# A change to a kernel

A Trainium2 kernel in Tile. Each change is traced through the code before it is run; then its result is given, and at the end why.

## The inputs

From the reference program:

~~~python
kernel_name = 'mk_conv_attn_hybrid_d2_conv_nchw256_52d0c3'
~~~

The reference program's inputs, by name, type and shape:

~~~text
x: float32 [1, 256, 48, 48]
L0_conv_Wq: float32 [256, 256]
L0_conv_bq: float32 [256]
L0_conv_Wk: float32 [256, 256]
L0_conv_bk: float32 [256]
L0_conv_Wv: float32 [256, 256]
L0_conv_bv: float32 [256]
L0_conv_Wo: float32 [256, 256]
L0_conv_bo: float32 [256]
L1_attn_W0: float32 [256, 256]
L1_attn_b0: float32 [256]
L1_attn_Ws: float32 [256, 64]
L1_attn_bs: float32 [64]
L1_attn_Wqkv: float32 [256, 768]
L1_attn_bqkv: float32 [768]
L1_attn_Wout: float32 [256, 256]
L1_attn_bout: float32 [256]
L1_ffn_Wg: float32 [256, 8]
L1_ffn_bg: float32 [8]
L1_ffn_W1: float32 [8, 256, 1024]
L1_ffn_b1: float32 [8, 1024]
L1_ffn_W2: float32 [8, 1024, 256]
L1_ffn_b2: float32 [8, 256]
~~~

## The kernel

This version passes the check below. Parts that the changes do not touch are left out, as marked.

~~~python
from contextlib import ExitStack
import concourse.bass as bass
import concourse.tile as tile
from concourse import mybir
from concourse.masks import make_identity
from concourse._compat import with_exitstack
FP = mybir.dt.float32
AF = mybir.ActivationFunctionType
ALU = mybir.AluOpType
AX = mybir.AxisListType
PSUM = bass.MemoryType.PSUM
P = 128
C = 256
NT = 2304
NTT = NT // P
NH = 4
DK = 64
NF = NH * NT
TG = 256
QB = 2 * TG
NQB = NF // QB
NPAIR = NF // (2 * P)
LOW, HIGH = 1e-12, 1e20
S = 64
H1 = 8
D1 = 32
E = 8
HID = 1024
NHC = HID // P
BIG = 1.5 * 2.0**30
NSL = (2 * NT - E) // P + E
TBLOCKS = [(t, min(512, NT - t)) for t in range(0, NT, 512)]
def bc(ap, shape):
    return ap.unsqueeze(2).to_broadcast(shape)
class InOrder:
    def __init__(self, tc, engine):
        self.tc, self.engine = tc, engine
    def __getattr__(self, name):
        def issue(*args, **kwargs):
            return self.tc.keep_in_program_order(getattr(self.engine, name)(*args, **kwargs))
        return issue
@with_exitstack
def layers(
    ctx: ExitStack,
    tc: tile.TileContext,
    bad,
# ... lines 47 to 50 left out
):
    nc = tc.nc
    x_v = x[0].rearrange("(c p) h w -> p c (h w)", p=P)
    out_v = out[0].rearrange("(c p) h w -> p c (h w)", p=P)
    const = ctx.enter_context(tc.tile_pool(name="const", bufs=1))
    pe, dve, act, pool = (InOrder(tc, e) for e in (nc.tensor, nc.vector, nc.scalar, nc.gpsimd))
    small = ctx.enter_context(tc.tile_pool(name="small", bufs=2))
    ident = const.tile([P, P], FP, name="ident")
    make_identity(nc, ident)
    ones = const.tile([P, P], FP, name="ones")
    nc.vector.memset(ones, 1.0)
    gmat = const.tile([P, 16, 8], FP, name="gmat")
    nc.gpsimd.memset(gmat, 0.125)
    nc.gpsimd.affine_select(
        out=gmat, in_=gmat, pattern=[[-8, 16], [0, 8]], compare_op=ALU.is_ge,
        fill=0.0, base=0, channel_multiplier=1,
    )
    nc.gpsimd.affine_select(
        out=gmat, in_=gmat, pattern=[[8, 16], [0, 8]], compare_op=ALU.is_ge,
        fill=0.0, base=7, channel_multiplier=-1,
    )
    mhalf = const.tile([P, NTT], FP, name="mhalf")
    nc.vector.memset(mhalf, -0.5)
    rank = const.tile([P, NTT, E], FP, name="rank")
    nc.gpsimd.iota(
        rank, pattern=[[0, NTT], [-1, E]], base=E, channel_multiplier=0,
        allow_small_or_imprecise_dtypes=True,
    )
    not_before = const.tile([P, P], FP, name="not_before")
    nc.gpsimd.memset(not_before, -1.0)
    nc.gpsimd.affine_select(
        out=not_before, in_=not_before, pattern=[[-1, P]], compare_op=ALU.is_ge,
        fill=0.0, base=0, channel_multiplier=1,
    )
    same_e = const.tile([P, E, NTT], FP, name="same_e")
    nc.vector.memset(same_e, 1.0)
    nc.vector.memset(same_e[:, :, 0:1], 0.0)
    steps = const.tile([P, P], FP, name="steps")
    nc.gpsimd.iota(
        steps, pattern=[[1, P]], base=0, channel_multiplier=0, allow_small_or_imprecise_dtypes=True
    )
    dram = ctx.enter_context(tc.tile_pool(name="dram", bufs=1, space=bass.MemoryType.DRAM))
    tn_d = dram.tile([NT + P, C], FP, name="tn_d")
    t_d = dram.tile([NT + P, C], FP, name="t_d")
    empty = const.tile([P, C], FP, name="empty")
    nc.vector.memset(empty, 0.0)
    token1 = const.tile([P, NTT], FP, name="token1")
    nc.gpsimd.iota(
        token1, pattern=[[P, NTT]], base=1, channel_multiplier=1, allow_small_or_imprecise_dtypes=True
    )
    lim = const.tile([P, NSL], FP, name="lim")
    nc.vector.tensor_scalar(lim, steps[:, 0:NSL], float(P), None, ALU.mult)
    at_big = const.tile([P, NSL], FP, name="at_big")
    nc.vector.tensor_scalar(at_big, lim, BIG, None, ALU.add)
    back = const.tile([P, P], FP, name="back")
    nc.vector.tensor_scalar(back, steps, -1.0, None, ALU.mult)
    wk = const.tile([P, 2, NTT, 2], FP, name="wk")
    for k in range(2):
        nc.vector.tensor_copy(wk[:, k, :, 0], token1)
    spare = const.tile([P, 1], FP, name="spare")
    nc.gpsimd.iota(
        spare, pattern=[[0, 1]], base=NT + 1, channel_multiplier=1, allow_small_or_imprecise_dtypes=True
    )
    stats = const.tile([P, NTT, 2], FP, name="stats")
    rstd_t = const.tile([P, NTT], FP, name="rstd_t")
    sw = const.tile([P, NTT, S], FP, name="sw")
    swT = const.tile([P, NTT // 2, P], FP, name="swT")
    ts_sum = const.tile([P, 2 * S], FP, name="ts_sum")
    sw_sum = const.tile([P, S], FP, name="sw_sum")
    t_sb = const.tile([P, NTT, C + E], FP, name="t_sb")
    t_flat = t_sb.rearrange("p i d -> p (i d)")
    layer0 = ExitStack()
    l0 = layer0.enter_context(tc.tile_pool(name="l0", bufs=1))
    x_sb = l0.tile([P, 2, NT], FP, name="x_sb")
    for c in range(2):
        for h in range(2):
            cols = slice(h * NT // 2, (h + 1) * NT // 2)
            nc.sync.dma_start(out=x_sb[:, c, cols], in_=x_v[:, c, cols])
    proj = ExitStack()
    pj = proj.enter_context(tc.tile_pool(name="proj", bufs=1))
    brow = const.tile([76, P], FP, name="brow")
    bcol = const.tile([P, 76], FP, name="bcol")
    B_Q, B_K, B_0, B_QK, B_OUT = 64, 66, 68, 70, 74
    def load_biases():
        nc.sync.dma_start(out=brow[0:64, :], in_=b1.rearrange("e (f p) -> (e f) p", p=P))
        for r, (b, n) in {64: (bq, 2), 66: (bk, 2), 68: (b0, 2), 70: (bqkv, 4), 74: (bout, 2)}.items():
            nc.sync.dma_start(
                out=brow[r : r + n, :], in_=b[0 : n * P].rearrange("(f p) -> f p", p=P)
            )
    raws = {}
    for W, name in ((Wq, "Wq"), (Wk, "Wk"), (Wv, "Wv"), (Wo, "Wo")):
        raws[name] = pj.tile([P, 2, C], FP, name=f"{name}_raw")
        if name == "Wv":
            load_biases()
        nc.sync.dma_start(out=raws[name], in_=W.rearrange("(c p) n -> p c n", p=P))
    def load_bcast(src, n, name):
        t = const.tile([P, n], FP, name=name)
        nc.sync.dma_start(out=t, in_=src.partition_broadcast(P))
        return t
    bv_bc = load_bcast(bv, C, "bv_bc")
    bo_bc = load_bcast(bo, C, "bo_bc")
    bs_bc = load_bcast(bs, S, "bs_bc")
    bg_bc = load_bcast(bg, E, "bg_bc")
    bvrow = const.tile([1, C], FP, name="bvrow")
    nc.sync.dma_start(out=bvrow, in_=bqkv[2 * C : 3 * C].unsqueeze(0))
    def load_rows(src, n, name):
        t = const.tile([P, 2, n], FP, name=name)
        nc.sync.dma_start(out=t, in_=src.rearrange("(c p) n -> p c n", p=P))
        return t
    W0_sb = load_rows(W0, C, "W0_sb")
    Ws_sb = load_rows(Ws, S, "Ws_sb")
    Wqkv_sb = load_rows(Wqkv, 3 * C, "Wqkv_sb")
    Wg_sb = load_rows(Wg, E, "Wg_sb")
    Wout_sb = const.tile([P, 2, C + E], FP, name="Wout_sb")
    for h in range(H1):
        at = ((h // 2) % 2 * 2 + h // 4) * D1
        nc.sync.dma_start(
            out=Wout_sb[at : at + D1, h % 2, 0:C], in_=Wout[h * D1 : (h + 1) * D1, :]
        )
    bout_bc = const.tile([P, C + E], FP, name="bout_bc")
    nc.sync.dma_start(out=bout_bc[:, 0:C], in_=bout.partition_broadcast(P))
    Wl = const.tile([P, 2, S + E], FP, name="Wl")
    bl_bc = const.tile([P, S], FP, name="bl_bc")
    cs_bc = const.tile([P, E], FP, name="cs_bc")
    nc.sync.dma_start(out=tn_d[NT : NT + P, :], in_=empty)
    nc.sync.dma_start(out=t_d[NT : NT + P, :], in_=empty)
    def rsqrt(dst, var, eps, n):
        ve = small.tile([P, n], FP, name="ve", tag="ve")
        nc.vector.tensor_scalar(ve, var, eps, None, ALU.add)
        nc.gpsimd.tensor_tensor(dst, ve, mhalf[:, 0:n], ALU.pow)
    kk = l0.tile([P, 2, NT], FP, name="kk")
    q2 = l0.tile([P, NF], FP, name="q2")
    v_sb = l0.tile([P, NTT, C], FP, name="v_sb")
    WoT = l0.tile([P, 2, C], FP, name="WoT")
    with proj, tc.tile_pool(name="ps_pj", bufs=5, space=PSUM) as ps_pj, tc.tile_pool(
        name="ps_w", bufs=2, space=PSUM
    ) as ps_w:
        def transposed(dst, raw):
            pw = ps_w.tile([P, 2, C], FP, name="pw", tag="pw")
            for ci in range(2):
                for co in range(2):
                    nc.tensor.transpose(
                        pw[:, ci, co * P : (co + 1) * P], raw[:, co, ci * P : (ci + 1) * P], ident
                    )
            nc.scalar.copy(dst, pw)
            return dst
        WqT = transposed(pj.tile([P, 2, C], FP, name="WqT"), raws["Wq"])
        WkT = transposed(pj.tile([P, 2, C], FP, name="WkT"), raws["Wk"])
        st = pj.tile([P, 2, 6, 6], FP, name="st")
        mv = pj.tile([P, 2, 2], FP, name="mv")
# ... lines 201 to 205 left out
        pg = ps_w.tile([P, 512], FP, name="pw", tag="pw")
        nc.tensor.matmul(pg[:, 0:2], gm, mv[:, :, 0], start=True, stop=True)
        mean = pj.tile([P, 2], FP, name="mean")
        nc.vector.tensor_copy(mean, pg[:, 0:2])
        dm = pj.tile([P, 2], FP, name="dm")
# ... lines 211 to 213 left out
        pg2 = ps_w.tile([P, 512], FP, name="pw", tag="pw")
        nc.tensor.matmul(pg2[:, 0:2], gm, dm, start=True, stop=True)
        rstd = pj.tile([P, 2], FP, name="rstd")
        rsqrt(rstd, pg2[:, 0:2], 1e-5, 2)
        xn = t_flat[:, 0 : 2 * NT].rearrange("p (c n) -> p c n", c=2)
        pb = ps_w.tile([P, 512], FP, name="pw", tag="pw")
        nc.tensor.transpose(pb[:, 0:76], brow, ident[0:76, 0:76])
        nc.vector.tensor_copy(bcol, pb[:, 0:76])
        bq8 = pj.tile([P, 2], FP, name="bq8")
        nc.vector.tensor_scalar(bq8, bcol[:, B_Q : B_Q + 2], 0.125, None, ALU.mult)
        for bi, (t0, tn) in enumerate(TBLOCKS):
# ... lines 225 to 230 left out
            for m in range(2):
                cols = slice(m * P, (m + 1) * P)
                pq = ps_pj.tile([P, 512], FP, name="pp", tag="pp")
                pk = ps_pj.tile([P, 512], FP, name="pp", tag="pp")
# ... lines 235 to 258 left out
            if bi == 0:
                WvT = transposed(pj.tile([P, 2, C], FP, name="WvT"), raws["Wv"])
                transposed(WoT, raws["Wo"])
        for i in range(NTT):
            pv = ps_pj.tile([P, 512], FP, name="pp", tag="pp")
# ... lines 264 to 269 left out
            if i == 0:
                W0T = transposed(pj.tile([P, 2, C], FP, name="W0T"), W0_sb)
                WoutT = transposed(pj.tile([P, 2, C], FP, name="WoutT"), Wout_sb)
        nc.vector.tensor_copy(Wl[:, :, S : S + E], Wg_sb)
        brep = pj.tile([P, 4, P], FP, name="brep")
        for k, b in enumerate((B_0, B_0 + 1, B_OUT, B_OUT + 1)):
            nc.vector.tensor_copy(brep[:, k, :], bcol[:, b : b + 1].to_broadcast([P, P]))
        pw = ps_w.tile([P, 512], FP, name="pw", tag="pw")
# ... lines 278 to 307 left out
    ends_of = const.tile([P, 2, NQB], FP, name="ends_of")
    q4 = q2.rearrange("p (h t) -> p h t", h=NH)
    side = layer0.enter_context(tc.tile_pool(name="side", bufs=1))
    OT = side.tile([P, 2, 2, TG], FP, name="OT")
    tn = side.tile([P, 6, C], FP, name="tn")
    tnT = side.tile([P, 3, 2, P], FP, name="tnT")
    def in_turn(work):
        return [w for _, w in sorted(work, key=lambda rank_work: rank_work[0])]
    def out_proj(i, ps):
# ... lines 317 to 327 left out
        def add():
            dve.tensor_tensor(t_sb[:, i, 0:C], ps[:, 0:C], bo_bc, ALU.add)
        def spread():
            s6 = small.tile([P, 6], FP, name="s6", tag="s6")
            dve.bn_stats(s6, t_sb[:, i, 0:C])
            dve.bn_aggr(stats[:, i, :], s6)
            ve = small.tile([P, 1], FP, name="ve", tag="ve")
            dve.tensor_scalar(ve, stats[:, i, 1:2], 1e-5, None, ALU.add)
            pool.tensor_tensor(rstd_t[:, i : i + 1], ve, mhalf[:, 0:1], ALU.pow)
            return ve
        def norm():
            dve.tensor_scalar(
                tn[:, i % 6, :], t_sb[:, i, 0:C], stats[:, i, 0:1], rstd_t[:, i : i + 1],
                ALU.subtract, ALU.mult,
            )
        return [(2, add), (3, spread), (7, norm)]
    def turn(i, ps):
        for c in range(2):
            pe.transpose(ps[:, C + c * P : C + (c + 1) * P], tn[:, i % 6, c * P : (c + 1) * P], ident)
        def keep():
            act.copy(tnT[:, i % 3], ps[:, C : 2 * C].rearrange("p (c t) -> p c t", c=2))
        return [(4, keep)]
    def slices(i, ps):
# ... lines 351 to 354 left out
        lg = small.tile([P, S], FP, name="lg", tag="lg")
        sm = small.tile([P, 1], FP, name="sm", tag="sm")
        nm = small.tile([P, 1], FP, name="nm", tag="nm")
        def logits():
            dve.tensor_tensor(lg, ps[:, 0:S], bl_bc, ALU.add)
            dve.tensor_reduce(nm, lg, AX.X, ALU.max, negate=True)
        def exps():
            act.activation(lg, lg, AF.Exp, bias=nm, accum_out=sm)
        def gates():
            sd = small.tile([P, 1], FP, name="sd", tag="sd")
            dve.tensor_scalar(
                sd, stats[:, i, 1:2], 1e-5, rstd_t[:, i : i + 1], ALU.add, ALU.mult
            )
            cm = small.tile([P, E], FP, name="cm", tag="cm")
            dve.tensor_scalar(cm, cs_bc, stats[:, i, 0:1], None, ALU.mult)
            dve.scalar_tensor_tensor(
                t_sb[:, i, C : C + E], ps[:, S : S + E], sd, cm, ALU.mult, ALU.add
            )
        def weights():
            dve.reciprocal(sm, sm)
            dve.tensor_scalar(sw[:, i, :], lg, sm, None, ALU.mult)
# ... lines 376 to 382 left out
        def add():
            new = ps[:, 128 : 128 + 2 * S]
            if i == 0:
                dve.tensor_copy(ts_sum, new)
                dve.tensor_copy(sw_sum, sw[:, i, :])
            else:
                dve.tensor_tensor(ts_sum, ts_sum, new, ALU.add)
                dve.tensor_tensor(sw_sum, sw_sum, sw[:, i, :], ALU.add)
        return [(10, add)]
    def attention():
        with tc.tile_pool(name="pexp", bufs=5) as pexp, tc.tile_pool(
            name="att", bufs=2
        ) as at_p, tc.tile_pool(name="ps_s", bufs=2, space=PSUM) as ps_s, tc.tile_pool(
            name="ps_av", bufs=1, space=PSUM
        ) as ps_av, tc.tile_pool(name="ps_side", bufs=1, space=PSUM) as ps_side:
            def largest(b):
                g, hp = divmod(b, 2)
                row = at_p.tile([1, QB], FP, name="row", tag="row")
                for k in range(QB // P):
                    h, t = 2 * hp + k * P // TG, g * TG + k * P % TG
                    mx = at_p.tile([P, 2 * len(TBLOCKS)], FP, name="mx", tag="mx")
                    for m in range(2):
                        for bi, (t0, n) in enumerate(TBLOCKS):
                            ps = ps_s.tile([P, 2, 512], FP, name="s", tag="s")
# ... lines 407 to 414 left out
                    nmx = at_p.tile([P, 1], FP, name="nmx", tag="nmx")
                    dve.tensor_reduce(nmx, mx, AX.X, ALU.max, negate=True)
                    pr = ps_s.tile([P, 2, 512], FP, name="s", tag="s")
# ... lines 418 to 420 left out
            def scores(b, pair, row):
                g, hp = divmod(b, 2)
                m, i = divmod(pair, NTT)
                s = ps_s.tile([P, 2, 512], FP, name="s", tag="s")
                for c in range(2):
                    keys = slice(i * P + c * DK, i * P + (c + 1) * DK)
                    for j in range(2):
# ... lines 428 to 433 left out
                        )
                if row is not None:
                    for j in range(2):
                        for c in range(2):
                            out = s[c * DK : (c + 1) * DK, j, :]
                            pe.matmul(out, ones[0:1, 0:DK], row, start=False, stop=True)
                p = pexp.tile([P, 2, 512], FP, name="p", tag="p")
                act.activation(p, s, AF.Exp)
                return p
            def sums(pair, p, st):
                if pair == 0:
                    st["first"] = p
                elif pair == 1:
                    st["acc"] = at_p.tile([P, 2, 512], FP, name="acc", tag="acc")
                    dve.tensor_add(st["acc"], st["first"], p)
                else:
                    dve.tensor_add(st["acc"], st["acc"], p)
            def times_values(pair, p, st):
                m, i = divmod(pair, NTT)
                if pair == 0:
                    st["av"] = ps_av.tile([P, 2, QB], FP, name="av", tag="av")
                for c in range(2):
                    h = 2 * m + c
                    for r in range(2):
                        rows = slice(r * DK, (r + 1) * DK)
                        pe.matmul(
                            st["av"][c * DK : (c + 1) * DK, r, :], v_sb[rows, i, h * DK : (h + 1) * DK],
                            p[rows, c, :], start=(pair == 0), stop=(pair == NPAIR - 1),
                        )
            def close(st):
                both = st["both"] = at_p.tile([P, QB], FP, name="both", tag="both")
                dve.tensor_add(both, st["acc"][:, 0, :], st["acc"][:, 1, :])
                up = at_p.tile([P, QB], FP, name="up", tag="up")
                dve.tensor_reduce(up, st["av"].rearrange("p r q -> p q r"), AX.X, ALU.add)
                o = st["o"] = at_p.tile([P, TG], FP, name="o", tag="o")
                low = at_p.tile([DK, QB], FP, name="low", tag="low")
                def lower():
                    act.copy(low, up[DK:P, :])
                def halves():
                    for j in range(2):
                        qs = slice(j * TG, (j + 1) * TG)
                        dve.tensor_add(o[j * DK : (j + 1) * DK, :], up[0:DK, qs], low[:, qs])
                return [lower, halves]
            def follow(k):
                pa = ps_side.tile([P, 512], FP, name="pa", tag="pa")
                pb = ps_side.tile([P, 512], FP, name="pb", tag="pb")
                work = []
                for lag, (step, ps) in enumerate(
                    ((out_proj, pa), (turn, pa), (slices, pb), (gather, pb))
                ):
                    if 0 <= k - 2 - lag < NTT - 2:
                        work.extend(step(k - 2 - lag, ps))
                return work, pb
            def between(b, st):
                work, pb = follow(b if b < NQB - 1 else NQB + 3)
# ... lines 489 to 493 left out
                rinv = at_p.tile([P, TG], FP, name="rinv", tag="rinv")
                def invert():
                    dve.reciprocal(rinv, pb[:, 256:512])
                def divide():
                    dve.tensor_mul(OT[:, (b // 2) % 2, b % 2, :], st["o"], rinv)
                def extremes():
                    dve.tensor_reduce(ends_of[:, 0, b : b + 1], st["both"], AX.X, ALU.max)
                    dve.tensor_reduce(ends_of[:, 1, b : b + 1], pb[:, 256:512], AX.X, ALU.min)
                work.extend([(0, invert), (1, divide), (11, extremes)])
                return in_turn(work)
            later = []
            before = behind = None
            drained = 0
            for b in range(NQB):
                row = largest(b) if shifted else None
                st = {}
                for pair in range(NPAIR):
                    p = scores(b, pair, row)
                    if pair == 1 and behind is not None:
                        later.extend(between(b - 1, behind))
                    if before is not None:
                        before()
                    sums(pair, p, st)
                    if pair == 0 and behind is not None:
                        later.extend(close(behind))
                    elif later:
                        later.pop(0)()
                    elif b == NQB - 1 and pair < NPAIR - 1 and drained < 4:
                        work, _ = follow(NQB - 1 + drained)
                        later.extend(in_turn(work))
                        drained += 1
                        for _ in later[:2]:
                            later.pop(0)()
                    def before(pair=pair, p=p, st=st):
                        times_values(pair, p, st)
# ... lines 529 to 538 left out
    attention()
    sums_done, tail = ExitStack(), ExitStack()
    ps_den = sums_done.enter_context(tc.tile_pool(name="ps_den", bufs=1, space=PSUM))
    ps_o = tail.enter_context(tc.tile_pool(name="ps_o", bufs=6, space=PSUM))
    den = ps_den.tile([P, S], FP, name="den")
    pts = ps_den.tile([P, 2 * S], FP, name="pts")
    def weights_transposed(j0, n):
        pt = ps_o.tile([P, 512], FP, name="pt", tag="pm")
        for k in range(n):
            pe.transpose(
                pt[:, k * P : (k + 1) * P],
                sw[:, 2 * (j0 + k) : 2 * (j0 + k) + 2, :].rearrange("p a s -> p (a s)"), ident,
            )
        act.copy(swT[:, j0 : j0 + n, :], pt[:, 0 : n * P].rearrange("p (k t) -> p k t", k=n))
    for k, step in enumerate((out_proj, turn, slices)):
        work = []
        for i in range(NTT - 2, NTT):
            work.extend(step(i, ps_o.tile([P, 512], FP, name="pm", tag="pm")))
# ... lines 557 to 574 left out
    wts = ctx.enter_context(tc.tile_pool(name="wts", bufs=1))
    w2_sb = wts.tile([P, E, NHC, C], FP, name="w2_sb")
    for e in range(E):
        nc.sync.dma_start(out=w2_sb[:, e], in_=W2[e].rearrange("(f p) d -> p f d", p=P))
    b2_bc = wts.tile([P, E * C], FP, name="b2_bc")
    nc.sync.dma_start(out=b2_bc, in_=b2.rearrange("e d -> (e d)").partition_broadcast(P))
    fp = ctx.enter_context(tc.tile_pool(name="ffn", bufs=2))
    route = ctx.enter_context(tc.tile_pool(name="route", bufs=1))
    gating = ExitStack()
    gp = gating.enter_context(tc.tile_pool(name="gate", bufs=1))
    with tc.tile_pool(name="sa", bufs=1) as sa:
        tw = sa.tile([P, C + E], FP, name="tw")
        with sums_done, tc.tile_pool(name="ps_b", bufs=4, space=PSUM) as ps_b, tc.tile_pool(
            name="ps_sc", bufs=1, space=PSUM
        ) as ps_sc:
            dve.tensor_tensor(ts_sum, ts_sum, pts, ALU.add)
            ph = ps_b.tile([P, 2, S], FP, name="ph", tag="mm")
            for m in range(2):
                for c in range(2):
                    pe.matmul(
                        ph[:, m, :], W0_sb[:, c, m * P : (m + 1) * P], ts_sum[:, c * S : (c + 1) * S],
                        start=(c == 0), stop=(c == 1),
                    )
            rd = sa.tile([P, S], FP, name="rd")
            dve.tensor_scalar(rd, den, 1e-9, None, ALU.add)
            dve.reciprocal(rd, rd)
            dr = sa.tile([P, S], FP, name="dr")
            dve.tensor_mul(dr, den, rd)
            def times_dr(b, n):
                t = sa.tile([P, n, S], FP, name=f"dr{b}")
                dve.tensor_tensor(
                    t, bc(bcol[:, b : b + n], [P, n, S]), dr.unsqueeze(1).to_broadcast([P, n, S]),
                    ALU.mult,
                )
                return t
            b0dr = times_dr(B_0, 2)
            hsT = sa.tile([P, 2, S], FP, name="hsT")
            dve.tensor_tensor(hsT, ph, rd.unsqueeze(1).to_broadcast([P, 2, S]), ALU.mult)
            dve.tensor_tensor(hsT, hsT, b0dr, ALU.add)
            qk = sa.tile([P, 2, 2, S], FP, name="qk")
            phs = []
            for u in range(2):
                ph = ps_b.tile([P, 2, S], FP, name="ph", tag="mm")
                phs.append(ph)
                for kind in range(2):
                    j = 2 * kind + u
                    for c in range(2):
                        pe.matmul(
                            ph[:, kind, :], Wqkv_sb[:, c, j * P : (j + 1) * P], hsT[:, c, :],
                            start=(c == 0), stop=(c == 1),
                        )
# ... lines 626 to 628 left out
            psc = ps_sc.tile([P, 2, 512], FP, name="psc")
# ... lines 630 to 637 left out
            vs = sa.tile([S, C], FP, name="vs")
            pv = ps_b.tile([S, C], FP, name="pv", tag="mm")
# ... lines 640 to 646 left out
            am = sa.tile([P, 2, 2], FP, name="am")
            dve.tensor_reduce(am, sc, AX.X, ALU.max)
            a = sa.tile(by_head, FP, name="a")
            dve.tensor_tensor(a, sc, am.unsqueeze(3).to_broadcast(by_head), ALU.subtract)
            act.activation(a, a, AF.Exp, scale=float(D1) ** -0.5)
            act.copy(vs, pv)
            aT = sa.tile([S, 2, 2, P], FP, name="aT")
            for v in range(2):
                pa = ps_b.tile([S, 2, P], FP, name="pa", tag="mm")
# ... lines 656 to 659 left out
                else:
                    act.copy(aT[:, v], pa)
            dve.tensor_reduce(am, a, AX.X, ALU.add)
            dve.reciprocal(am, am)
            pk = ps_b.tile([P, 4, D1], FP, name="pk", tag="mm")
# ... lines 665 to 672 left out
            tok_sb = sa.tile([P, 4, D1], FP, name="tok_sb")
# ... lines 674 to 676 left out
            pt = ps_b.tile([P, 2, S], FP, name="pt2", tag="mm")
            pe.transpose(
                pt.rearrange("p w s -> p (w s)"), tok_sb.rearrange("p a d -> p (a d)"), ident
            )
            tokT = sa.tile([P, 2, 2, S], FP, name="tokT")
            dve.tensor_copy(tokT, pt.unsqueeze(2).to_broadcast([P, 2, 2, S]))
            pw = ps_b.tile([P, C + E], FP, name="pw", tag="mm")
            for w in range(2):
# ... lines 685 to 689 left out
        def normed(i0):
            tn2 = norm.tile([P, 6, C], FP, name="tn2", tag="tn2")
            for i in range(i0, i0 + 6):
                act.activation(
                    tn2[:, i - i0, :], t_sb[:, i, 0:C], AF.Identity,
                    bias=shift[:, i : i + 1], scale=rstd_t[:, i : i + 1],
                )
            nc.sync.dma_start(
                out=tn_d[i0 * P : (i0 + 6) * P, :].rearrange("(i p) c -> p i c", p=P), in_=tn2
            )
        shift = const.tile([P, NTT], FP, name="shift")
        with tc.tile_pool(name="ps_y0", bufs=8, space=PSUM) as ps_y0, tc.tile_pool(
            name="norm", bufs=2
        ) as norm:
            for i0 in range(0, NTT, 6):
                pys = [ps_y0.tile([P, C + E], FP, name="py", tag="py") for _ in range(6)]
                for k, py in enumerate(pys):
                    j, u = divmod(i0 + k, 2)
                    rows = slice(u * S, (u + 1) * S)
                    pe.matmul(py, swT[rows, j, :], tw[rows, :], start=True, stop=(u == 0))
                for k in range(1, 6, 2):
                    pe.matmul(pys[k], ident, t_sb[:, i0 + k, :], start=False, stop=True)
                for k, py in enumerate(pys):
                    i = i0 + k
                    s6 = small.tile([P, 6], FP, name="s6", tag="s6")
                    if k % 2 == 0:
                        dve.tensor_tensor(t_sb[:, i, :], t_sb[:, i, :], py, ALU.add)
                        dve.bn_stats(s6, t_sb[:, i, 0:C])
                    else:
                        dve.bn_stats(s6, py[:, 0:C])
                        act.copy(t_sb[:, i, :], py)
                    dve.bn_aggr(stats[:, i, :], s6)
                these = slice(i0, i0 + 6)
                ve = small.tile([P, 6], FP, name="ve6", tag="ve6")
                dve.tensor_scalar(ve, stats[:, these, 1], 1e-5, None, ALU.add)
                pool.tensor_tensor(rstd_t[:, these], ve, mhalf[:, 0:6], ALU.pow)
                pool.tensor_tensor(shift[:, these], stats[:, these, 0], rstd_t[:, these], ALU.mult)
                pool.tensor_scalar(shift[:, these], shift[:, these], -1.0, None, ALU.mult)
                nc.sync.dma_start(
                    out=t_d[i0 * P : (i0 + 6) * P, :].rearrange("(i p) c -> p i c", p=P),
                    in_=t_sb[:, these, 0:C],
                )
                if i0 > 0:
                    normed(i0 - 6)
            normed(NTT - 6)
    expert_i = route.tile([1, NSL], mybir.dt.int32, name="expert_i")
    slot_w = route.tile([P, NSL], FP, name="slot_w")
    slot_t = route.tile([P, NSL], mybir.dt.int32, name="slot_t")
    b1_e = bcol[:, 0 : E * NHC].rearrange("p (e f) -> p e f", e=E)
    b2_e = b2_bc.rearrange("p (e d) -> p e d", e=E)
    with gating, tc.tile_pool(name="onehot", bufs=1) as oh, tc.tile_pool(
        name="ps_lg", bufs=1, space=PSUM
    ) as ps_lg:
        full = [P, NTT, E]
        lg = gp.tile(full, FP, name="lg")
# ... lines 745 to 750 left out
        sel = gp.tile([P, 2, NTT, E], FP, name="sel")
        def first_max(v, n):
            m = gp.tile([P, NTT], FP, name=f"m{n}")
            dve.tensor_reduce(m, v, AX.X, ALU.max)
            key = gp.tile(full, FP, name=f"key{n}")
            dve.tensor_tensor(key, v, bc(m, full), ALU.is_equal)
            dve.tensor_mul(key, key, rank)
            km = gp.tile([P, NTT], FP, name=f"km{n}")
            dve.tensor_reduce(km, key, AX.X, ALU.max)
            dve.tensor_tensor(sel[:, n], key, bc(km, full), ALU.is_equal)
            return m
        m1 = first_max(lg, 0)
        lg2 = gp.tile(full, FP, name="lg2")
        dve.scalar_tensor_tensor(lg2, sel[:, 0], -3.0e38, lg, ALU.mult, ALU.add)
        m2 = first_max(lg2, 1)
        both = gp.tile([P, E, NTT], FP, name="both")
        dve.tensor_tensor(both.rearrange("p e i -> p i e"), sel[:, 0], sel[:, 1], ALU.add)
        bothf = both.rearrange("p e i -> p (e i)")
        pto = ps_lg.tile([P, E * NTT], FP, name="pto")
        pe.matmul(pto, ones, bothf, start=True, stop=True)
        pin = ps_lg.tile([P, E, NTT], FP, name="pin")
        pe.matmul(pin.rearrange("p e i -> p (e i)"), not_before, bothf, start=True, stop=True)
        e2 = gp.tile([P, NTT], FP, name="e2")
        dve.tensor_sub(e2, m2, m1)
        act.activation(e2, e2, AF.Exp)
        act.activation(gp.tile([P, 1], FP, name="table"), e2[:, 0:1], AF.Gelu)
        upto = gp.tile([P, E, NTT], FP, name="upto")
# ... lines 778 to 781 left out
        over = gp.tile([P, E, NTT], FP, name="over")
# ... lines 783 to 786 left out
        ntl = gp.tile([P, E], FP, name="ntl")
        dve.tensor_reduce(ntl, over, AX.X, ALU.add)
        pos = gp.tile([P, E, NTT], FP, name="pos")
        dve.tensor_tensor(pos, upto, pin, ALU.add)
        ends = gp.tile([P, E], FP, name="ends")
        dve.tensor_tensor_scan(ends, ones[:, 0:E], ntl, 0.0, ALU.mult, ALU.add)
        w1st = gp.tile([P, NTT], FP, name="w1st")
        dve.tensor_scalar(w1st, e2, 1.0, None, ALU.add)
        base = gp.tile([P, E], FP, name="base")
        dve.tensor_sub(base, ends, ntl)
        dve.reciprocal(wk[:, 0, :, 1], w1st)
        dve.scalar_tensor_tensor(pos, bc(base, [P, E, NTT]), float(P), pos, ALU.mult, ALU.add)
        dve.tensor_mul(wk[:, 1, :, 1], e2, wk[:, 0, :, 1])
        dve.tensor_tensor(
            sel, sel, pos.rearrange("p e i -> p i e").unsqueeze(1).to_broadcast([P, 2, NTT, E]), ALU.mult
        )
        K = 2 * NTT
        slot = gp.tile([P, 2, NTT], FP, name="slot")
        dve.tensor_reduce(slot, sel, AX.X, ALU.add)
        slot = slot.rearrange("p k i -> p (k i)")
        first_slot = gp.tile([P, K], FP, name="first_slot")
        dve.tensor_scalar(first_slot, slot, 0.5 - P // 2, BIG, ALU.add, ALU.add)
        row = gp.tile([P, K], FP, name="row")
        dve.scalar_tensor_tensor(row, first_slot, -BIG, slot, ALU.add, ALU.subtract)
        in_tile = oh.tile([P, K, NSL], FP, name="in_tile")
        what = oh.tile([P, K, 2, NSL], FP, name="what")
        in_row = t_flat[:, 0 : K * P].rearrange("p (k r) -> p k r", r=P)
        pw = ps_lg.tile([P, 2, NSL], FP, name="pw")
        G = 9
        wkf = wk.rearrange("p k i w -> p (k i) w")
        def find_tile(k, n):
            ks = slice(k, k + n)
            dve.tensor_tensor(
                in_tile[:, ks, :], bc(first_slot[:, ks], [P, n, NSL]),
                at_big.unsqueeze(1).to_broadcast([P, n, NSL]), ALU.is_equal,
            )
        for k in range(0, K, G):
            ks = slice(k, k + G)
            if k % NTT == 0:
                find_tile(k, NTT)
            pool.tensor_tensor(
                what[:, ks], in_tile[:, ks, :].unsqueeze(2).to_broadcast([P, G, 2, NSL]),
                wkf[:, ks, :].unsqueeze(3).to_broadcast([P, G, 2, NSL]), ALU.mult,
            )
            dve.tensor_tensor(
# ... lines 832 to 839 left out
        past = gp.tile([P, NSL, E], FP, name="past")
        dve.tensor_tensor(
            past, bc(steps[:, 0:NSL], [P, NSL, E]), ends.unsqueeze(1).to_broadcast([P, NSL, E]), ALU.is_ge
        )
        ex = gp.tile([P, NSL], FP, name="ex")
        dve.tensor_reduce(ex, past, AX.X, ALU.add)
        dve.tensor_scalar(expert_i, ex[0:1, :], float(E - 1), None, ALU.min)
        empties = gp.tile([P, NSL], FP, name="empties")
        dve.tensor_scalar(empties, pw[:, 0, :], 0.0, spare, ALU.is_equal, ALU.mult)
        dve.scalar_tensor_tensor(empties, pw[:, 0, :], -1.0, empties, ALU.add, ALU.add)
        dve.tensor_scalar(slot_t, empties, 0.0, float(NT + P - 1), ALU.max, ALU.min)
        dve.tensor_copy(slot_w, pw[:, 1, :])
    def expert_of(s, engine):
        return nc.values_load(
            expert_i[:, s : s + 1], engines=(engine,), min_val=0, max_val=E - 1,
            skip_runtime_bounds_check_because="it is counted from 0 and cut at E - 1",
        )
    with tc.tile_pool(name="ps_h", bufs=3, space=PSUM) as ps_h, tc.tile_pool(
        name="ps_y", bufs=2, space=PSUM
    ) as ps_y, tc.tile_pool(name="ps_t", bufs=2, space=PSUM) as ps_t, tc.tile_pool(
        name="ps_j", bufs=1, space=PSUM
    ) as ps_j:
        def load(s):
            xs = fp.tile([P, C], FP, name="xs", tag="xs")
            nc.gpsimd.indirect_dma_start(
                out=xs, out_offset=None, in_=tn_d[:, :],
                in_offset=bass.IndirectOffsetOnAxis(ap=slot_t[:, s : s + 1], axis=0),
                bounds_check=NT + P - 1, oob_is_err=True,
            )
            w1 = fp.tile([P, 2, HID], FP, name="w1", tag="w1")
            e = expert_of(s, mybir.EngineType.SP)
            nc.sync.dma_start(
                out=w1, in_=W1[bass.ds(e, 1)].rearrange("e (c p) f -> p (e c) f", p=P)
            )
            return xs, w1
        def turn(xs):
            pt = ps_t.tile([P, 2, P], FP, name="pt", tag="pt")
            for c in range(2):
                pe.transpose(pt[:, c, :], xs[:, c * P : (c + 1) * P], ident)
            xT = fp.tile([P, 2, P], FP, name="xT", tag="xT")
            dve.tensor_copy(xT, pt)
            return xT
        def first(s, xT, w1):
            e = expert_of(s, mybir.EngineType.Activation)
            hid = fp.tile([P, NHC, P], FP, name="hid", tag="hid")
            for f0 in range(0, NHC, 4):
                ph = ps_h.tile([P, 4, P], FP, name="ph", tag="ph")
                for f in range(f0, f0 + 4):
                    for c in range(2):
                        pe.matmul(
                            ph[:, f - f0, :], w1[:, c, f * P : (f + 1) * P], xT[:, c, :],
                            start=(c == 0), stop=(c == 1),
                        )
                for f in range(f0, f0 + 4):
                    act.activation(
                        hid[:, f, :], ph[:, f - f0, :], AF.Gelu, bias=b1_e[:, bass.ds(e, 1), f],
                    )
            return hid
        def second(s, hid, meanwhile):
            e = expert_of(s, mybir.EngineType.PE)
            py = ps_y.tile([P, C], FP, name="py", tag="py")
            for f in range(NHC):
                pe.matmul(
                    py, hid[:, f, :],
                    w2_sb[:, bass.ds(e, 1), f, :].rearrange("p e d -> p (e d)"),
                    start=(f == 0), stop=(f == NHC - 1),
                )
                if f == 2:
                    meanwhile()
            e = expert_of(s, mybir.EngineType.DVE)
            y = fp.tile([P, C], FP, name="y", tag="y")
            dve.tensor_tensor(
                y, py, b2_e[:, bass.ds(e, 1), :].rearrange("p e d -> p (e d)"), ALU.add
            )
            dve.tensor_scalar(y, y, slot_w[:, s : s + 1], None, ALU.mult)
            nc.gpsimd.indirect_dma_start(
                out=t_d[:, :], out_offset=bass.IndirectOffsetOnAxis(ap=slot_t[:, s : s + 1], axis=0),
                in_=y, in_offset=None, bounds_check=NT + P - 1, oob_is_err=True,
                compute_op=ALU.add,
            )
        loaded = {s: load(s) for s in range(2)}
        turned, hid = {}, {}
        def turn_next(s):
            if s < NSL:
                xs, w1 = loaded.pop(s)
                turned[s] = turn(xs), w1
        def judge():
            both = fp.tile([P, 2], FP, name="both", tag="judge")
            for k, op in enumerate((ALU.max, ALU.min)):
                dve.tensor_reduce(both[:, k : k + 1], ends_of[:, k, :], AX.X, op)
            dve.tensor_scalar(both[:, 0:1], both[:, 0:1], HIGH, None, ALU.is_gt)
            dve.tensor_scalar(both[:, 1:2], both[:, 1:2], LOW, None, ALU.is_lt)
            dve.tensor_tensor(both[:, 0:1], both[:, 0:1], both[:, 1:2], ALU.max)
            pm = ps_j.tile([1, P], FP, name="pm")
            pe.transpose(pm, both[:, 0:1], ident)
            dve.tensor_reduce(bad, pm, AX.X, ALU.max)
        turn_next(0)
        for s in range(NSL):
            if s + 2 < NSL:
                loaded[s + 2] = load(s + 2)
            hid[s] = first(s, *turned.pop(s))
            if s == 0:
                turn_next(1)
            else:
                second(s - 1, hid.pop(s - 1), lambda: turn_next(s + 1))
            if s == 4 and bad is not None:
                judge()
        second(NSL - 1, hid.pop(NSL - 1), lambda: None)
    with tc.tile_pool(name="fin", bufs=3) as fin, tc.tile_pool(
        name="ps_f", bufs=4, space=PSUM
    ) as ps_f:
        for t0, n in TBLOCKS:
            tt = fin.tile([P, 4, C], FP, name="tt", tag="tt")
            nc.sync.dma_start(
                out=tt[:, 0 : n // P, :], in_=t_d[t0 : t0 + n, :].rearrange("(i p) c -> p i c", p=P)
            )
            ob = fin.tile([P, 2, 512], FP, name="ob", tag="ob")
            for c in range(2):
                pt = ps_f.tile([P, 512], FP, name="pt", tag="pt")
                for k in range(n // P):
                    nc.tensor.transpose(
                        pt[:, k * P : (k + 1) * P], tt[:, k, c * P : (c + 1) * P], ident
                    )
                if c == 0:
                    nc.vector.tensor_copy(ob[:, c, 0:n], pt[:, 0:n])
                else:
                    nc.scalar.copy(ob[:, c, 0:n], pt[:, 0:n])
            nc.sync.dma_start(out=out_v[:, :, t0 : t0 + n], in_=ob[:, :, 0:n])
@with_exitstack
def kernel_body(ctx: ExitStack, tc: tile.TileContext, *args):
    verdict = ctx.enter_context(tc.tile_pool(name="verdict", bufs=1))
    bad = verdict.tile([1, 1], mybir.dt.int32, name="bad")
    layers(tc, bad, *args)
    again = tc.nc.values_load(
        bad, min_val=0, max_val=1, skip_runtime_bounds_check_because="it is the result of a comparison"
    )
    with tc.If(again > 0):
        layers(tc, None, *args)
_INS = [
    "x",
# ... lines 980 to 985 left out
_OUTS = [((1, 256, 48, 48), "float32")]
def kernel(**inputs):
    import numpy as _np
    import concourse.bacc as _bacc
    import concourse.tile as _tile
    from concourse import mybir as _mybir
    from concourse.bass_utils import run_bass_kernel_spmd as _run
    nc = _bacc.Bacc("TRN2", target_bir_lowering=False, num_devices=1)
    arrays, args = {}, []
    for name in _INS:
        a = _np.ascontiguousarray(inputs[name])
        arrays[f"in_{name}_dram"] = a
        args.append(nc.dram_tensor(f"in_{name}_dram", a.shape, _mybir.dt.from_np(a.dtype), kind="ExternalInput").ap())
    for i, (shape, dtype) in enumerate(_OUTS):
        dt = _mybir.dt.from_np(_np.dtype(dtype))
        args.append(nc.dram_tensor(f"out_{i}_dram", shape, dt, kind="ExternalOutput").ap())
    with _tile.TileContext(nc) as tc:
        kernel_body(tc, *args)
    r = _run(nc, [arrays], core_ids=[0])
    got = tuple(r.results[0][f"out_{i}_dram"] for i in range(len(_OUTS)))
    return got[0]
~~~

## The check

Each version is built for the chip and then run in the instruction-level simulator with its race detector on. The run must end, and the outputs must be finite and agree with the reference within bounds. A version can fail by a data race, a semaphore race, a deadlock, NaN or inf, wrong values, a read of memory that it has not written, or a refusal by the build. The simulator fills memory that was never written with NaN and refuses most reads of bytes that still belong to an earlier tile. Tile gives a tile its slot at its first write; tiles of one tag take their slots in the order in which the code first writes them, while other ready work may be reordered; a deadlock over slots is found when the kernel is built. The race detector takes semaphore waits and drains, with what follows from them, as order. Queue order serves between TensorE's matmuls and transposes, except in the row-tile case below; on another engine it does not order a compute instruction's write after an earlier compute instruction's read, whatever the distance. It also counts as data races, when nothing orders them, two engines on one PSUM bank and 32-partition quadrant, reads included; two matmuls from different row tiles of one tiling mode into one bank and quadrant; and two Pool instructions in which different Q7 cores both read or both write the same 16 partitions, the cores being counted from each operand's start partition. A wait on an engine's compute instruction covers its earlier compute instructions. Most reads of SBUF or PSUM bytes last written under another tensor's name are refused, padding included.

## Change 1, to the kernel above

~~~diff
--- before.py
+++ after.py
@@ -1,4 +1,5 @@
 from contextlib import ExitStack
+from itertools import cycle
 import concourse.bass as bass
 import concourse.tile as tile
 from concourse import mybir
@@ -29,6 +30,7 @@
 NHC = HID // P
 BIG = 1.5 * 2.0**30
 NSL = (2 * NT - E) // P + E
+SURE = 2 * NT // P
 TBLOCKS = [(t, min(512, NT - t)) for t in range(0, NT, 512)]
 def bc(ap, shape):
     return ap.unsqueeze(2).to_broadcast(shape)
@@ -53,7 +55,9 @@
     x_v = x[0].rearrange("(c p) h w -> p c (h w)", p=P)
     out_v = out[0].rearrange("(c p) h w -> p c (h w)", p=P)
     const = ctx.enter_context(tc.tile_pool(name="const", bufs=1))
-    pe, dve, act, pool = (InOrder(tc, e) for e in (nc.tensor, nc.vector, nc.scalar, nc.gpsimd))
+    pe, dve, act, pool, sp = (
+        InOrder(tc, e) for e in (nc.tensor, nc.vector, nc.scalar, nc.gpsimd, nc.sync)
+    )
     small = ctx.enter_context(tc.tile_pool(name="small", bufs=2))
     ident = const.tile([P, P], FP, name="ident")
     make_identity(nc, ident)
@@ -578,7 +582,7 @@
         nc.sync.dma_start(out=w2_sb[:, e], in_=W2[e].rearrange("(f p) d -> p f d", p=P))
     b2_bc = wts.tile([P, E * C], FP, name="b2_bc")
     nc.sync.dma_start(out=b2_bc, in_=b2.rearrange("e d -> (e d)").partition_broadcast(P))
-    fp = ctx.enter_context(tc.tile_pool(name="ffn", bufs=2))
+    fp = ctx.enter_context(tc.tile_pool(name="ffn", bufs=1))
     route = ctx.enter_context(tc.tile_pool(name="route", bufs=1))
     gating = ExitStack()
     gp = gating.enter_context(tc.tile_pool(name="gate", bufs=1))
@@ -732,6 +736,7 @@
                 if i0 > 0:
                     normed(i0 - 6)
             normed(NTT - 6)
+    used_i = route.tile([1, 1], mybir.dt.int32, name="used_i")
     expert_i = route.tile([1, NSL], mybir.dt.int32, name="expert_i")
     slot_w = route.tile([P, NSL], FP, name="slot_w")
     slot_t = route.tile([P, NSL], mybir.dt.int32, name="slot_t")
@@ -844,6 +849,7 @@
         ex = gp.tile([P, NSL], FP, name="ex")
         dve.tensor_reduce(ex, past, AX.X, ALU.add)
         dve.tensor_scalar(expert_i, ex[0:1, :], float(E - 1), None, ALU.min)
+        dve.tensor_scalar(used_i, ends[0:1, E - 1 : E], float(NSL), None, ALU.min)
         empties = gp.tile([P, NSL], FP, name="empties")
         dve.tensor_scalar(empties, pw[:, 0, :], 0.0, spare, ALU.is_equal, ALU.mult)
         dve.scalar_tensor_tensor(empties, pw[:, 0, :], -1.0, empties, ALU.add, ALU.add)
@@ -854,36 +860,43 @@
             expert_i[:, s : s + 1], engines=(engine,), min_val=0, max_val=E - 1,
             skip_runtime_bounds_check_because="it is counted from 0 and cut at E - 1",
         )
-    with tc.tile_pool(name="ps_h", bufs=3, space=PSUM) as ps_h, tc.tile_pool(
-        name="ps_y", bufs=2, space=PSUM
-    ) as ps_y, tc.tile_pool(name="ps_t", bufs=2, space=PSUM) as ps_t, tc.tile_pool(
+    with tc.tile_pool(name="ps_h", bufs=1, space=PSUM) as ps_h, tc.tile_pool(
+        name="ps_y", bufs=1, space=PSUM
+    ) as ps_y, tc.tile_pool(name="ps_t", bufs=1, space=PSUM) as ps_t, tc.tile_pool(
         name="ps_j", bufs=1, space=PSUM
     ) as ps_j:
+        def ring(pool, n, shape, name):
+            return cycle([pool.tile(shape, FP, name=f"{name}{k}") for k in range(n)])
+        ring_xs, ring_w1 = ring(fp, 2, [P, C], "xs"), ring(fp, 2, [P, 2, HID], "w1")
+        ring_xT, ring_hid = ring(fp, 2, [P, 2, P], "xT"), ring(fp, 2, [P, NHC, P], "hid")
+        ring_y = ring(fp, 2, [P, C], "y")
+        ring_ph, ring_py = ring(ps_h, 3, [P, 4, P], "ph"), ring(ps_y, 2, [P, C], "py")
+        ring_pt = ring(ps_t, 2, [P, 2, P], "pt")
         def load(s):
-            xs = fp.tile([P, C], FP, name="xs", tag="xs")
+            xs = next(ring_xs)
             nc.gpsimd.indirect_dma_start(
                 out=xs, out_offset=None, in_=tn_d[:, :],
                 in_offset=bass.IndirectOffsetOnAxis(ap=slot_t[:, s : s + 1], axis=0),
                 bounds_check=NT + P - 1, oob_is_err=True,
             )
-            w1 = fp.tile([P, 2, HID], FP, name="w1", tag="w1")
+            w1 = next(ring_w1)
             e = expert_of(s, mybir.EngineType.SP)
             nc.sync.dma_start(
                 out=w1, in_=W1[bass.ds(e, 1)].rearrange("e (c p) f -> p (e c) f", p=P)
             )
             return xs, w1
         def turn(xs):
-            pt = ps_t.tile([P, 2, P], FP, name="pt", tag="pt")
+            pt = next(ring_pt)
             for c in range(2):
                 pe.transpose(pt[:, c, :], xs[:, c * P : (c + 1) * P], ident)
-            xT = fp.tile([P, 2, P], FP, name="xT", tag="xT")
+            xT = next(ring_xT)
             dve.tensor_copy(xT, pt)
             return xT
         def first(s, xT, w1):
             e = expert_of(s, mybir.EngineType.Activation)
-            hid = fp.tile([P, NHC, P], FP, name="hid", tag="hid")
+            hid = next(ring_hid)
             for f0 in range(0, NHC, 4):
-                ph = ps_h.tile([P, 4, P], FP, name="ph", tag="ph")
+                ph = next(ring_ph)
                 for f in range(f0, f0 + 4):
                     for c in range(2):
                         pe.matmul(
@@ -897,7 +910,7 @@
             return hid
         def second(s, hid, meanwhile):
             e = expert_of(s, mybir.EngineType.PE)
-            py = ps_y.tile([P, C], FP, name="py", tag="py")
+            py = next(ring_py)
             for f in range(NHC):
                 pe.matmul(
                     py, hid[:, f, :],
@@ -907,7 +920,7 @@
                 if f == 2:
                     meanwhile()
             e = expert_of(s, mybir.EngineType.DVE)
-            y = fp.tile([P, C], FP, name="y", tag="y")
+            y = next(ring_y)
             dve.tensor_tensor(
                 y, py, b2_e[:, bass.ds(e, 1), :].rearrange("p e d -> p (e d)"), ALU.add
             )
@@ -934,25 +947,38 @@
             pe.transpose(pm, both[:, 0:1], ident)
             dve.tensor_reduce(bad, pm, AX.X, ALU.max)
         turn_next(0)
-        for s in range(NSL):
-            if s + 2 < NSL:
+        for s in range(SURE):
+            hid[s] = first(s, *turned.pop(s))
+            if s + 2 <= SURE:
                 loaded[s + 2] = load(s + 2)
-            hid[s] = first(s, *turned.pop(s))
             if s == 0:
                 turn_next(1)
             else:
                 second(s - 1, hid.pop(s - 1), lambda: turn_next(s + 1))
             if s == 4 and bad is not None:
                 judge()
-        second(NSL - 1, hid.pop(NSL - 1), lambda: None)
-    with tc.tile_pool(name="fin", bufs=3) as fin, tc.tile_pool(
+        second(SURE - 1, hid.pop(SURE - 1), lambda: None)
+        used = nc.values_load(
+            used_i, min_val=0, max_val=NSL,
+            skip_runtime_bounds_check_because="it is a sum of counts, cut at NSL",
+        )
+        with ExitStack() as more:
+            for s in range(SURE, NSL):
+                more.enter_context(tc.If(used > s))
+                if s + 1 < NSL:
+                    loaded[s + 1] = load(s + 1)
+                second(s, first(s, *turned.pop(s)), lambda: turn_next(s + 1))
+    with tc.tile_pool(name="fin", bufs=len(TBLOCKS)) as fin, tc.tile_pool(
         name="ps_f", bufs=4, space=PSUM
     ) as ps_f:
+        tts = []
         for t0, n in TBLOCKS:
             tt = fin.tile([P, 4, C], FP, name="tt", tag="tt")
-            nc.sync.dma_start(
+            tts.append(tt)
+            sp.dma_start(
                 out=tt[:, 0 : n // P, :], in_=t_d[t0 : t0 + n, :].rearrange("(i p) c -> p i c", p=P)
             )
+        for (t0, n), tt in zip(TBLOCKS, tts):
             ob = fin.tile([P, 2, 512], FP, name="ob", tag="ob")
             for c in range(2):
                 pt = ps_f.tile([P, 512], FP, name="pt", tag="pt")
@@ -964,7 +990,7 @@
                     nc.vector.tensor_copy(ob[:, c, 0:n], pt[:, 0:n])
                 else:
                     nc.scalar.copy(ob[:, c, 0:n], pt[:, 0:n])
-            nc.sync.dma_start(out=out_v[:, :, t0 : t0 + n], in_=ob[:, :, 0:n])
+            sp.dma_start(out=out_v[:, :, t0 : t0 + n], in_=ob[:, :, 0:n])
 @with_exitstack
 def kernel_body(ctx: ExitStack, tc: tile.TileContext, *args):
     verdict = ctx.enter_context(tc.tile_pool(name="verdict", bufs=1))
~~~

### Trace

1. The hunks in order.
- `cycle` is imported; `SURE = 2 * NT // P` = 36, with NSL = 4600 // 128 + 8 = 43.
- `sp`: an in-order wrapper on `nc.sync`.
- Pool `ffn` goes from bufs 2 to 1.
- New `used_i`, [1, 1] int32 in `route`, written by `dve.tensor_scalar(used_i, ends[0:1, E - 1 : E], float(NSL), None, ALU.min)`.
- `ps_h`, `ps_y`, `ps_t` go to bufs 1; named rings: xs 2, w1 2, xT 2, hid 2, y 2, ph 3, py 2, pt 2.
- `load`, `turn`, `first`, `second` take `next(ring_*)` in place of tagged tiles.
- The main loop runs s = 0..35, with `first(s)` before `load(s + 2)`; slots 36..42 sit in nested `tc.If(used > s)`.
- `fin` goes to bufs 5; all `tt` loads come first; loads and stores use `sp`.

2. Do the PSUM banks fit? ph is 4·128·4 = 2048 B, three banks; py 1024 B, two banks; pt 1024 B, two banks; `pm` one bank. The total is 8 of 8, equal to 3 + 2 + 2 + 1 before. `ps_lg` is closed earlier and `ps_f` opens later. Each ring tile has its own name, so each has its own tag with one slot. All are first written in the main loop, outside any `If`.

3. SBUF of `ffn`: two each of xs 1 KiB, w1 8 KiB, xT 1 KiB, hid 4 KiB, y 1 KiB gives 30 KiB, unchanged apart from the `judge` tag, which shrinks.

4. Does `fin` still fit? tt is 4·256·4 = 4 KiB and ob 2·512·4 = 4 KiB, so five bufs take 40 KiB against 24 KiB. The open pools then include:
- `wts`: w2_sb 64 KiB plus b2_bc 8 KiB = 72.
- `ffn` 30, `route` under 1, `small` about 1.
- `const`: t_sb 19008 B, sw 4608, swT 4608, Wqkv_sb 6144, W0_sb 2048, Wout_sb 2112, and smaller tiles near 14 KiB, about 51 KiB printed.

The sum is about 154 + 40 = 194 KiB, against about 208 KiB usable by the Trainium skill, "SBUF — State Buffer". The closing of `layer0` is not printed. The earlier phase holds the same 154 KiB plus `onehot` (in_tile 36·43·4 = 6192 B, what 12384 B) and `gate` near 8 KiB, about 180 KiB, which leaves no room for l0's 90 KiB, so it is closed there. The margin is over 10 KiB.

5. A ring tile is one tensor rewritten, so each read must be traced before the next write. For w1 and xs, `load(s)` is called in rising s, so slot s uses tile s % 2.
- Prologue: load(0) → w10, load(1) → w11; `turn_next(0)` reads xs0.
- s = 0: `first(0)` reads w10; load(2) rewrites xs0 and w10 after both reads; `turn_next(1)` reads xs1.
- s = 1: `first(1)` reads w11; load(3) rewrites xs1, already turned; `second(0)` calls `turn_next(2)`, reading xs0 from load(2).
- s = 17: `first(17)` reads w11; load(19) rewrites it; xs1 of slot 17 was turned at s = 16.
- s = 34: load(36) → xs0, w10, after `first(34)`; `turn_next(35)`.
- s = 35: 37 <= 36 is false, no load; `second(34)` turns slot 36.

The move of `hid[s] = first(...)` above the load is what keeps w1 right, and Tile tracks the write after read on the same tile.

6. xT, pt, hid, py, y, ph. `turn(s + 1)` writes xT[(s + 1) % 2], last read by `first(s - 1)`, one trip earlier. `first(s)` writes hid[s % 2], last read by `second(s - 2)` in trip s − 1. py and y alternate per `second`. ph advances two per `first`: ph0, ph1, then ph2, ph0. Each region restarts with `start=(c == 0)` and its group ends before the next opens. The accumulation in py is interrupted at `f == 2` by transposes into pt, another bank, so its written-bits survive. No live value is overwritten.

7. Inside the `If` chain. s = 36: load(37) → xs1, w11, last read by `turn(35)` and `first(35)`; `first(36)` reads xT0 and w10, written outside; hid0 was last read by `second(34)`; `turn_next(37)` writes xT1. s = 37: load(38) rewrites w10, read by `first(36)` one level up, and xs0, turned at s = 35. s = 42: no load, and `turn_next(43)` does nothing since 43 < 43 is false. Every `pop` finds its key. Because the blocks nest, level s + 1 runs only if level s ran, so its xT and w1 are always written. No slot is allocated inside a branch.

8. Is `used` the right count? `ends` is the running sum of `ntl` over experts, so `ends[0, 7]` is the number of slot tiles. The lines that form `over` are left out; `base = ends - ntl` and `pos = base·128 + pos` treat `ntl` as tiles per expert. With 4608 assignments the count is at least 36 and at most 43. Slot tile s holds tokens only if s < used, which is `used > s`. Skipped tiles would have added only into spare rows through `spare`, rows 2304 and up, which the output never reads.

9. Legality of `used_i`: a VectorE fp32 to int32 write on partition 0, an exact small integer, written while `ends` is alive in `gate` and before `values_load`; `route` stays open. The load carries `min_val=0, max_val=NSL`. Its neighbours on VectorE write `expert_i` and `empties`, other tiles.

10. Registers and nesting: seven levels, each with four `expert_of` loads, and in the second `layers` call all of it within `tc.If(again > 0)`. Per engine one expert value is live at a time, plus `used`. The Trainium skill does not say what depth the builder accepts; this stays an open risk.

11. Does the tail read `t_d` after the last accumulate? The scatters with `compute_op=ALU.add` all name `t_d[:, :]`, one tracked DRAM tile, in the main loop and in the branches. `second(35)` may still be in flight at the branch. The Trainium skill, "DMA: Bandwidth & Descriptors", states that an accumulating DMA must wait for the earlier one's semaphore. Tile generates those waits from the tile's access history, and an `If` block is scheduled as a unit, not interleaved with the code after it.

12. Can `sp` order deadlock? It chains five loads, then five stores. Five `tt` tiles have five slots, so no load waits on a release; five `ob` tiles have five slots too. `ps_f` has 4 slots for 10 `pt` tiles, each freed by its copy, which needs only a free `ob`. The last block, t0 = 2048, n = 256, loads and reads `tt[:, 0:2, :]` only. No cycle forms.

13. Weighing. Steps 5 to 7 found every ring read traced before its rewrite; banks and SBUF fit; the count covers all filled slots. The riskiest new access is load(s + 2) rewriting w1[s % 2], closed by `hid[s] = first(s, *turned.pop(s))` standing above it. What remains is the builder's handling of the nested `If` chain, a possible refusal or race that no printed line shows. The version is expected to pass.

Verdict before the run: it passes the check (chance of passing: 77 in 100).

### Result

The version passed the check. It also gave the right result on a Trainium2 chip.

## Why change 1 passed

A near version deadlocked:

~~~text
DeadlockException: Deadlock detected!
Tile w1_12149 (needed by I-12144, BassTileConditionalBlock from kernel.py::957) is waiting for a slot of tag 'w1' (without tag= or offset=, a tile's tag is its name) of pool 'ffn' (bufs=2); all of that tag's slots are held by w1_11933, w1_12083.
If the tiles on a line above must be live at the same time, raise bufs= for their tag or give some of them another tag.
  line 1020, in kernel: with _tile.TileContext(nc) as tc:
~~~

From that version to this one (the hunks that bear on the fault; 4 others are left out):

~~~diff
--- before.py
+++ after.py
@@ -582,5 +583,5 @@
     b2_bc = wts.tile([P, E * C], FP, name="b2_bc")
     nc.sync.dma_start(out=b2_bc, in_=b2.rearrange("e d -> (e d)").partition_broadcast(P))
-    fp = ctx.enter_context(tc.tile_pool(name="ffn", bufs=2))
+    fp = ctx.enter_context(tc.tile_pool(name="ffn", bufs=1))
     route = ctx.enter_context(tc.tile_pool(name="route", bufs=1))
     gating = ExitStack()
@@ -860,11 +861,18 @@
             skip_runtime_bounds_check_because="it is counted from 0 and cut at E - 1",
         )
-    with tc.tile_pool(name="ps_h", bufs=3, space=PSUM) as ps_h, tc.tile_pool(
-        name="ps_y", bufs=2, space=PSUM
-    ) as ps_y, tc.tile_pool(name="ps_t", bufs=2, space=PSUM) as ps_t, tc.tile_pool(
+    with tc.tile_pool(name="ps_h", bufs=1, space=PSUM) as ps_h, tc.tile_pool(
+        name="ps_y", bufs=1, space=PSUM
+    ) as ps_y, tc.tile_pool(name="ps_t", bufs=1, space=PSUM) as ps_t, tc.tile_pool(
         name="ps_j", bufs=1, space=PSUM
     ) as ps_j:
+        def ring(pool, n, shape, name):
+            return cycle([pool.tile(shape, FP, name=f"{name}{k}") for k in range(n)])
+        ring_xs, ring_w1 = ring(fp, 2, [P, C], "xs"), ring(fp, 2, [P, 2, HID], "w1")
+        ring_xT, ring_hid = ring(fp, 2, [P, 2, P], "xT"), ring(fp, 2, [P, NHC, P], "hid")
+        ring_y = ring(fp, 2, [P, C], "y")
+        ring_ph, ring_py = ring(ps_h, 3, [P, 4, P], "ph"), ring(ps_y, 2, [P, C], "py")
+        ring_pt = ring(ps_t, 2, [P, 2, P], "pt")
         def load(s):
-            xs = fp.tile([P, C], FP, name="xs", tag="xs")
+            xs = next(ring_xs)
             nc.gpsimd.indirect_dma_start(
                 out=xs, out_offset=None, in_=tn_d[:, :],
@@ -872,5 +880,5 @@
                 bounds_check=NT + P - 1, oob_is_err=True,
             )
-            w1 = fp.tile([P, 2, HID], FP, name="w1", tag="w1")
+            w1 = next(ring_w1)
             e = expert_of(s, mybir.EngineType.SP)
             nc.sync.dma_start(
@@ -941,7 +949,7 @@
         turn_next(0)
         for s in range(SURE):
+            hid[s] = first(s, *turned.pop(s))
             if s + 2 <= SURE:
                 loaded[s + 2] = load(s + 2)
-            hid[s] = first(s, *turned.pop(s))
             if s == 0:
                 turn_next(1)
~~~

The weak place is the nested `tc.If(used > s)` chain, where each level reads a `w1` loaded one level up and each level but the last loads the next one.

The near version kept `fp.tile(..., name="w1", tag="w1")` with `bufs=2`. Its message states the rule: a new tile needs a free slot of its tag, and `w1_12149` found both held by `w1_11933` and `w1_12083`. By the spacing of the ids these are likely slot tiles 38, 36 and 37. Tile 37 is read inside the block that loads 38. Tile 36 was written outside the outer `If` and read inside it, so its release likely waits for that whole block. The deadlock was found at the build, so no program resulted.

Here `ring(fp, 2, [P, 2, HID], "w1")` makes two named tiles of one slot each. Both are first written by `load(0)` and `load(1)`, and `w1 = next(ring_w1)` only rewrites them, so no branch asks for a slot.

The rings bring a second condition, which comes from the code: `load(s + 2)` rewrites the tile that `first(s)` reads. Placing `hid[s] = first(s, *turned.pop(s))` above the load makes the read come first. With rings and the old order, slot s would use the weights of slot s + 2 (not run).

The trace in hindsight. Step 7 decided it with "No slot is allocated inside a branch", backed by step 2; step 5 closed the rewrite order. Step 13 ranked only the rewrite as riskiest and did not name the slot wait.

False steps:
- Step 2, "All are first written in the main loop": xs0, xs1, w10 and w11 are first written by `load(0)` and `load(1)`, and pt0 and xT0 by `turn_next(0)`, all before the loop; "outside any `If`" holds for the `tc.If(used > s)` chain, while the second `layers` call lies whole within `tc.If(again > 0)`.
- Step 4, "l0's 90 KiB": 3·18432 + 36864 + 2048 = 94208 B, 92 KiB.
- Step 10, "each with four `expert_of` loads": level 42 has no `load`, so it has three.

Steps 4 (closing of `layer0`) and 8 (`over`) rested on left-out lines. Steps 10 and 11 rested on guesses about the builder. The pass settles the SBUF fit, the nesting depth and the registers, and the detector reported no race on `t_d`.

To carry over. When a prefetching loop moves into nested `tc.If` blocks, count per tag the tiles written outside any of the enclosing blocks and read inside it, plus the new tile that the block itself loads, against `bufs`. When tagged tiles become a fixed ring, check that every read of a ring tile stands in the code before its next write.
